# A change to a kernel

A Trainium2 kernel in raw Bass. Each change is traced through the code before it is run; then its result is given, and at the end why.

## The inputs

From the reference program:

~~~python
kernel_name = 'mk_metaformer_d1_conv_nchw128_r4_4e395d'
_drawn_inputs = setup_inputs
def setup_inputs(seed: int=0):
    np.random.seed(seed)
    _w = jnp.asarray
    def _rec_inputs():
        import jax
        import jax.numpy as jnp
        _gk = jax.random.key(seed)
        x = -7.109e-05 + 0.9999 * jax.random.normal(jax.random.fold_in(_gk, 1), (8, 32, 64, 64), jnp.float32)
        return x
    x = _rec_inputs()
    def _L0_conv_setup():
        import jax, jax.numpy as jnp
        import numpy as np
        HEADS = 4
        WS = 8
        EPS = 1e-06
        key = jax.random.key(seed)
        k1, k2, k3 = jax.random.split(key, 3)
        B, C, H, W = (8, 32, 64, 64)
        x = jax.random.normal(k1, (B, C, H, W), dtype=jnp.float32)
        norm_w = jnp.ones((C,), dtype=jnp.float32)
        norm_b = jnp.zeros((C,), dtype=jnp.float32)
        qkv_w = jax.random.normal(k2, (3 * C, C), dtype=jnp.float32) * C ** (-0.5)
        qkv_b = jnp.zeros((3 * C,), dtype=jnp.float32)
        proj_w = jax.random.normal(k3, (C, C), dtype=jnp.float32) * C ** (-0.5)
        proj_b = jnp.zeros((C,), dtype=jnp.float32)
        return {'x': x, 'norm_w': norm_w, 'norm_b': norm_b, 'qkv_w': qkv_w, 'qkv_b': qkv_b, 'proj_w': proj_w, 'proj_b': proj_b}
    _L0_conv_all = _L0_conv_setup()
    _L0_conv_in = {k: v for k, v in _L0_conv_all.items() if k in ('norm_w', 'norm_b', 'qkv_w', 'qkv_b', 'proj_w', 'proj_b')}
    del _L0_conv_all
    def _L0_ffn_setup():
        import jax, jax.numpy as jnp
        import numpy as np
        B, N, D, C, E, K = (8, 2048, 32, 32, 8, 2)
        key = jax.random.key(seed)
        k0, k1, k2 = jax.random.split(key, 3)
        x = jax.random.normal(k0, (B, N, D), dtype=jnp.float32)
        router_w = jax.random.normal(k1, (D, E), dtype=jnp.float32) * 0.05
        router_b = jnp.zeros((E,), dtype=jnp.float32)
        expert_w = jax.random.normal(k2, (E, D, C), dtype=jnp.float32) * (1.0 / np.sqrt(D))
        expert_b = jnp.zeros((E, C), dtype=jnp.float32)
        return {'x': x, 'router_w': router_w, 'router_b': router_b, 'expert_w': expert_w, 'expert_b': expert_b}
    _L0_ffn_all = _L0_ffn_setup()
    _L0_ffn_in = {k: v for k, v in _L0_ffn_all.items() if k in ('router_w', 'router_b', 'expert_w', 'expert_b')}
    del _L0_ffn_all
    return {'x': x, 'L0_conv_norm_w': _L0_conv_in['norm_w'], 'L0_conv_norm_b': _L0_conv_in['norm_b'], 'L0_conv_qkv_w': _L0_conv_in['qkv_w'], 'L0_conv_qkv_b': _L0_conv_in['qkv_b'], 'L0_conv_proj_w': _L0_conv_in['proj_w'], 'L0_conv_proj_b': _L0_conv_in['proj_b'], 'L0_ffn_router_w': _L0_ffn_in['router_w'], 'L0_ffn_router_b': _L0_ffn_in['router_b'], 'L0_ffn_expert_w': _L0_ffn_in['expert_w'], 'L0_ffn_expert_b': _L0_ffn_in['expert_b']}
def setup_inputs(seed=0):
    import zlib
    import numpy as np
    out = dict(_drawn_inputs(seed))
    spreads = {'L0_conv_norm_w': (1.0, 0.2),
     'L0_conv_norm_b': (0.0, 0.1),
     'L0_conv_qkv_b': (0.0, 0.1),
     'L0_conv_proj_b': (0.0, 0.1),
     'L0_ffn_router_b': (0.0, 0.1),
     'L0_ffn_expert_b': (0.0, 0.1)}
    factors = {}
    for name, (base, spread) in spreads.items():
        noise = np.random.default_rng([zlib.crc32(name.encode()), seed]).standard_normal(out[name].shape)
        drawn = base * np.exp(spread * noise) if base else spread * noise
        out[name] = jnp.asarray(drawn.astype(out[name].dtype))
    for name, factor in factors.items():
        out[name] = (out[name] * factor).astype(out[name].dtype)
    return out
~~~

## The kernel

This version passes the check below. Parts that the changes do not touch are left out, as marked.

~~~python
from contextlib import ExitStack
import concourse.bass as bass
from concourse import mybir
B, C, H, W = 8, 32, 64, 64
HEADS, WS, E = 4, 8, 8
D = C // HEADS
TOK = WS * WS
NW = W // WS
P = 128
IMG = P // C
GROUPS = B // IMG
CHUNK = WS * W
BANDS = H // WS
CHUNKS = GROUPS * BANDS
QUAD = 4
QUADS = CHUNKS // QUAD
PAIRS = IMG // 2
HALVES = HEADS // 2
SPLITS, SLOTS = 3, 4
# ... lines 20 to 33 left out
def metaformer_block(nc, io):
    x_v = io["x"].rearrange("(g b) c y x -> g (b c) (y x)", b=IMG)
    out_v = io["out"].rearrange("(g b) c (n y) x -> (b c) g n (y x)", b=IMG, y=WS)
    with ExitStack() as ctx:
        def sb(name, shape, dt=F32):
            return ctx.enter_context(nc.sbuf_tensor(name, shape, dt))
        def sem(name):
            return ctx.enter_context(nc.semaphore(name))
# ... lines 42 to 47 left out
        x_rep = stage[:, :].rearrange("p (s b n) -> p s b n", s=SLOTS, b=IMG)
        centred = x_win
# ... lines 50 to 53 left out
        v_cols = sb("v_cols", [P, 2, NW * IMG * HALVES, 2, 2, D])
        v_flat = v_cols[:].rearrange("p u g b n d -> p (u g b n d)")
# ... lines 56 to 62 stand in the diff
        mean_flat = sb("mean_flat", [P, PIECES * (C + 1)])
        mean_pieces = [mean_flat[:, r * C:r * C + C] for r in range(PIECES)]
# ... lines 65 to 77 left out
        gate_copy = [q_sb, k_sb]
# ... lines 79 to 87 left out
        const, at = {}, 0
# ... lines 89 to 106 left out
        psum = ctx.enter_context(nc.psum_tensor("psum", [P, 8, 512], F32))
        bank = [psum[:, i, :] for i in range(8)]
        SHARED, OUT_BANK, TURN_BANKS = 0, 1, (6, 7)
        score_banks = psum[:, 2:6, :]
        x_loaded = [sem(f"x_loaded{q}") for q in range(QUADS)]
# ... lines 112 to 121 left out
        ln1, ln2 = norm_sems("ln1"), norm_sems("ln2")
# ... lines 123 to 141 left out
        score_ps = sem("score_ps")
        max_done = sem("max_done")
        shifted_done = sem("shifted_done")
# ... lines 145 to 147 left out
        o_turned = sem("o_turned")
# ... lines 149 to 151 left out
        proj_ps = sem("proj_ps")
        proj_kept = sem("proj_kept")
# ... lines 154 to 160 stand in the diff
        rep_ps = sem("rep_ps")
        rep_done = sem("rep_done")
# ... lines 163 to 166 left out
        gate_ps = sem("gate_ps")
        scaled_done = sem("scaled_done")
        gate_copied = sem("gate_copied")
        pool_scaled = sem("pool_scaled")
        y_step = sem("y_step")
        summed = sem("summed")
# ... lines 173 to 182 stand in the diff
        def wide(k):
            return small[:, k, :].unsqueeze(2).to_broadcast([P, CHUNK // E, E])
        def g(t):
            return t.rearrange("p (g e) -> p g e", e=E)
        class Gates:
            def __init__(self, quad):
                at = [x_win[:, (quad * QUAD + k) * CHUNK:(quad * QUAD + k + 1) * CHUNK] for k in range(QUAD)]
                self.logit, self.b = at[0], at[0]
# ... lines 191 to 205 stand in the diff
        def _(sp):
            per = BANDS // QUAD
            start = CHUNK
            sp.dma_start(stage[:, 0:start], x_v[0, :, 0:start]).then_inc(x_start_loaded, 16)
            for q in range(QUADS):
                skip = start if q == 0 else 0
                sp.dma_start(stage[:, q * QUAD * CHUNK + skip:(q + 1) * QUAD * CHUNK],
# ... lines 213 to 219 stand in the diff
                                 gate_parts[32 * j:32 * j + 32, :, :]).then_inc(gates_in[j], 16)
            def repeat_tokens(c):
# ... lines 222 to 238 stand in the diff
                    repeat_tokens(c + 3)
                if c % QUAD == 2 and c // QUAD + 1 < QUADS:
                    move_gates(c // QUAD + 1)
                sp.wait_ge(summed, c + 1)
                sp.dma_start(out_v[:, c // BANDS, c % BANDS, :], out_sb[:, c % 2, :]).then_inc(stored[c % 2], 16)
            for u in range(2):
                sp.wait_ge(stored[u], CHUNKS // 2 * 16)
        @block.gpsimd
        def _(pool):
# ... lines 248 to 264 left out
            def divide(n, hf):
                pool.wait_ge(o_recip, n * 2 + (hf + 1))
                t = o_tok[:, hf, :, :]
                for p in range(PAIRS):
                    last = pool.tensor_tensor(
# ... lines 270 to 272 left out
                        .to_broadcast([P, 8, 2, D]), ALU.mult)
                last.then_inc(o_normed, 1)
            def residual(n):
                pool.wait_ge(proj_kept, n + 1 + X2)
                at = slice(n * CHUNK, n * CHUNK + CHUNK)
                pool.tensor_tensor(act_all[:, at], proj_sb[:, :], x_win[:, at], ALU.add).then_inc(x2_done, 1)
# ... lines 279 to 282 left out
                pool.wait_ge(first_half, firsts[0])
            def equal(out, a, b):
# ... lines 285 to 291 stand in the diff
                elif n in (6, 14):
                    one = pool.tensor_tensor(g(w.b), g(w.a), rank8, ALU.mult)
                elif n == 8:
                    one = equal(g(w.mask1), g(w.b), wide(best_rank))
                elif n == 9:
                    follow(pool.tensor_scalar(w.rest, w.mask1, FAR, None, ALU.mult))
                    one = pool.tensor_tensor(w.rest, w.rest, w.logit_t, ALU.add)
                elif n == 11:
                    one = pool.tensor_tensor(small[:, near, :], small[:, second, :], small[:, best, :], ALU.subtract)
                elif n == 12:
                    one = pool.tensor_tensor(small[:, gap, :], small[:, near, :], small[:, rden, :], ALU.mult)
                elif n == 13:
                    one = equal(g(w.a), g(w.rest), wide(second))
                elif n == 16:
                    one = equal(g(w.mask2), g(w.b), wide(second_rank))
                elif n == 21:
                    one = pool.tensor_tensor(g(w.a), g(w.mask1), wide(p_best), ALU.mult)
                elif n == 22:
                    one = pool.tensor_tensor(g(w.b), g(w.mask2), wide(p_second), ALU.mult)
                elif n == 23:
# ... lines 312 to 324 stand in the diff
                    if 0 <= k < 4:
                        for n in EARLY_STEPS[k][part]:
                            gates(quad, n)
            divide(0, 0)
            for m in range(1, CHUNKS):
                early(m, 0)
                divide(m - 1, 1)
                early(m, 1)
                divide(m, 0)
                residual(m - 1)
            divide(CHUNKS - 1, 1)
# ... lines 336 to 352 stand in the diff
                        early(CHUNKS, 1)
# ... lines 354 to 360 stand in the diff
        def centre(pe, sems, quad, j, source, half=None, banks=(0, 1)):
            c = quad * QUAD + j
            if half != 1:
                pe.wait_ge(sems["squared"], c + (1 + XC - len(banks)))
            one = nc.tensor.matmul(bank[banks[j % len(banks)]][:, cols(half)], const["c_centre"][:, :], source(c, half),
                                   start=True, stop=True)
            if half != 0:
                one.then_inc(sems["centred_ps"], 1)
        def variances(pe, sems, quad, at=2):
            pe.wait_ge(sems["std_ready"], quad + ONE)
            pe.wait_ge(sems["squared"], quad * QUAD + (QUAD + XC))
# ... lines 372 to 376 left out
        CENTRE_BANKS, VAR_BANK = (0, 1, 2), 7
        def first_squares(quad, j):
            return (squares if quad % 2 == 0 else probs)[:, j, :]
        def piece_variances(pe, quad):
            pe.wait_ge(ln1["std_ready"], quad + ONE)
            pe.wait_ge(ln1["squared"], quad * QUAD + (QUAD + XC))
# ... lines 383 to 387 left out
            last.then_inc(ln1["var_ps"], 1)
        def piece_spread(pe, quad):
            pe.wait_ge(ln1["rstd_ready"], quad + (1 + ONE))
            pe.wait_ge(ln1["normed"], quad * QUAD + NORMED)
            for r in range(PIECES):
                for j in range(QUAD):
# ... lines 394 to 396 left out
                    if r == PIECES - 1:
                        one.then_inc(ln1["rstd_ps"], 1)
        def square(act, sems, quad, j, target, banks=(0, 1)):
            c = quad * QUAD + j
            centred = bank[banks[j % len(banks)]]
            act.wait_ge(sems["centred_ps"], c + 1)
            nc.scalar.activation(target[:, bass.ds(c * CHUNK, CHUNK)], centred[:, :], ACT.Copy)
            if j == 0:
                act.wait_ge(sems["var_ps"], quad + ONE)
            nc.scalar.activation(squares[:, j, :], centred[:, :], ACT.Square).then_inc(sems["squared"], 1)
        def first_square(act, quad, j):
            c = quad * QUAD + j
            bank_at = bank[CENTRE_BANKS[c % 3]]
            act.wait_ge(ln1["centred_ps"], c + 1)
            nc.scalar.activation(act_all[:, bass.ds(c * CHUNK, CHUNK)], bank_at[:, :], ACT.Copy)
            if j == 0 and quad >= 2:
                act.wait_ge(ln1["var_ps"], quad - 1 + ONE)
            nc.scalar.activation(first_squares(quad, j), bank_at[:, :], ACT.Square).then_inc(ln1["squared"], 1)
        def deviations(act, sems, quad, eps, at=VAR_BANK):
            act.wait_ge(sems["var_ps"], quad + (1 + ONE))
            act.wait_ge(sems["rstd_ready"], quad + ONE)
            nc.scalar.activation(std[:, 0:PIECE], bank[at][:, 0:PIECE], ACT.Sqrt, bias=eps
                                 ).then_inc(sems["std_ready"], 1)
        def normalise(dve, sems, quad, j, target, banks):
            c = quad * QUAD + j
            at = bass.ds(c * CHUNK, CHUNK)
            dve.wait_ge(sems["rstd_ps"], c + (1 + ONE))
            nc.vector.tensor_tensor(target[:, at], target[:, at], bank[banks[j % len(banks)]][:, :],
                                    ALU.mult).then_inc(sems["normed"], 1)
        @block.tensor
        def _(pe):
# ... lines 428 to 440 left out
            def first_centre(quad, js):
                for j in js:
# ... lines 443 to 447 left out
                    if c >= 3:
                        pe.wait_ge(ln1["squared"], c - 2 + XC)
                    nc.tensor.matmul(bank[CENTRE_BANKS[c % 3]][:, :], const["c_centre"][:, :], natural(c, None),
                                     start=True, stop=True).then_inc(ln1["centred_ps"], 1)
# ... lines 452 to 463 left out
            def queries(m):
                pe.wait_ge(x_cur_ready, m + 1)
                pe.wait_ge(proj_kept, m + 1)
                nc.tensor.matmul(bank[0][:, :], const["c_wq"][:, :], x_cur[:, :],
                                 start=True, stop=True).then_inc(q_ps, 1)
# ... lines 469 to 472 left out
            def values(m):
                pe.wait_ge(k_done, m + 1)
                after_early(m - 1)
                for w in range(NW):
                    for hl in range(2):
                        last = nc.tensor.matmul(bank[SHARED][64 * hl:64 * hl + 64, w * 64:w * 64 + 64],
                                                x_cur[:, w * TOK:w * TOK + TOK], const["c_wv"][:, hl, :],
                                                start=True, stop=True)
                last.then_inc(v_ps, 1)
            def scores(m, u, hf):
# ... lines 483 to 485 left out
                pe.wait_ge(shifted_done, m * 4 + hf * 2)
# ... lines 487 to 494 left out
                last.then_inc(score_ps, 1)
            def turn(n, v):
                if v % 2 == 0:
                    pe.wait_ge(shifted_done, n * 4 + (v // 2 + 1))
# ... lines 499 to 505 left out
            def weigh(n, u, v):
# ... lines 507 to 509 left out
                if v % 4 == 0:
                    pe.wait_ge(o_turned, n * 2 + hf)
# ... lines 512 to 522 left out
            def project(n, at=SHARED):
                pe.wait_ge(o_back, n * 2 + 2)
                nc.tensor.matmul(bank[at][:, :], const["c_wp"][:, :], o_chan[:, :],
                                 start=True, stop=True).then_inc(proj_ps, 1)
            def tokens(c, half):
                at = cols(half)
                return act_all[:, bass.ds(c * CHUNK + at.start, at.stop - at.start)]
            def chunk(m, u, first=False, final=False):
                before = (m - 1, 1 - u)
                for hf in range(2):
# ... lines 533 to 535 left out
                        at, back = before, NW
                    behind = not (first and hf == 0)
# ... lines 538 to 552 stand in the diff
                        weigh(*at, back - 2)
# ... lines 554 to 559 stand in the diff
                        pe.wait_ge(regroup_ready, 2)
                        nc.tensor.matmul(bank[SHARED][:, 0:2 * P], regroup[:, :], sel_sum[:, :], start=True, stop=True)
                        nc.tensor.matmul(bank[SHARED][:, 2 * P:2 * P + 2 * C], const["c_centre"][:, :],
# ... lines 563 to 569 left out
            def router(quad, at=SHARED):
                pe.wait_ge(ln2["squared"], quad * QUAD + (QUAD + XC))
                for j in range(QUAD):
                    cols_at = (quad * QUAD + j) * CHUNK
                    last = nc.tensor.matmul(bank[at][32 * j:32 * j + 32, :], const["c_router"][:, 0, 0:C],
                                            centred[:, cols_at:cols_at + CHUNK], start=True, stop=True)
                last.then_inc(logits_ps, 1)
            def early_norm(m):
                quad, k = (m - 2) // 6, (m - 2) % 6
                if 0 <= quad < EARLY:
                    pe.wait_ge(k_done, m + 2)
                    if k < QUAD:
                        pe.wait_ge(x2_done, quad * QUAD + k + 1 + X2)
# ... lines 583 to 587 left out
            def after_early(m):
                quad, k = (m - 2) // 6, (m - 2) % 6
                if 0 <= quad < EARLY:
                    if k < QUAD:
                        pe.wait_ge(ln2["squared"], quad * QUAD + k + 1 + XC)
                    elif k == QUAD:
                        pe.wait_ge(ln2["std_ready"], quad + 1 + ONE)
# ... lines 595 to 609 left out
            def replicate(c, first_bank):
                for b in range(2):
                    rows = slice(32 * b, 32 * b + 32)
                    last = nc.tensor.matmul(bank[first_bank + b][:, :], centre_rep[rows, :],
                                            act_all[rows, c * CHUNK:c * CHUNK + CHUNK], start=True, stop=True)
                last.then_inc(rep_ps, 1)
            def gate_pair(c, eh, pair):
                if pair == 0:
                    wait_past(pe, gate_copied, c * 2 + eh)
                    wait_past(pe, scaled_done, c * 4 + (2 * eh - 1))
                else:
                    wait_past(pe, scaled_done, c * 4 + 2 * eh)
# ... lines 622 to 626 left out
                last.then_inc(gate_ps, 1)
            def experts(c, eh):
                pe.wait_ge(scaled_done, c * 4 + (2 * eh + 2))
                pe.wait_ge(pool_scaled, c * 2 + (eh + 1))
                for b in range(IMG):
                    last = nc.tensor.matmul(bank[6 + c % 2][32 * b:32 * b + 32, :], we_centred[:, eh, :],
                                            scaled[eh][:, b, :], start=False, stop=(eh == 1),
                                            skip_group_check=True)
# ... lines 635 to 658 stand in the diff
                    else:
                        variances(pe, ln2, quad, at=0)
                        router(quad, at=1)
            turn(CHUNKS - 1, NW - 2)
# ... lines 663 to 677 stand in the diff
                        pe.wait_ge(gates_in[c % QUAD], c // QUAD * 16 + 16)
                    gate_pair(c, eh, 0)
                    gate_pair(c, eh, 1)
# ... lines 681 to 686 stand in the diff
                        bias(c)
            experts(CHUNKS - 1, 1)
        @block.scalar
        def _(act):
            for sems in (ln1, ln2):
                act.sem_inc(sems["squared"], XC)
                act.sem_inc(sems["std_ready"], ONE)
            act.sem_inc(exp_done, EXP)
            act.sem_inc(proj_kept, X2)
# ... lines 696 to 701 left out
            nc.scalar.activation(std[:, 0:3], const["c_eps"][:, :], ACT.Sqrt)
            for quad in range(QUADS):
# ... lines 704 to 715 left out
            def copy_queries(m, u):
                act.wait_ge(q_ps, m + 1)
                nc.scalar.activation(q_two[:, u, :], bank[0][:, :], ACT.Identity, bias=qb_scaled[:, 0:1],
                                     scale=SCALE).then_inc(q_done, 1)
# ... lines 720 to 724 left out
            def mask_keys(m, u, h):
                if h == 0:
                    act.wait_ge(k_done, m + 1)
                one = nc.scalar.activation(k_head[:, u, h, :], k_sb[:, :], ACT.Copy,
# ... lines 729 to 731 left out
            def copy_values(m, u):
                act.wait_ge(v_ps, m + 1)
                for hl in range(2):
                    nc.scalar.activation(v_cols[64 * hl:64 * hl + 64, u, :, hl, 0, :],
                                         bank[SHARED][64 * hl:64 * hl + 64, :].rearrange("p (g d) -> p g d", d=D),
                                         ACT.Copy).then_inc(v_done, 1)
            def exps(n, w):
                act.wait_ge(turned_ps, n * NW + (w + 1 + TURNED))
                nc.scalar.activation(probs[:, w % 4, :], bank[TURN_BANKS[w % 2]][:, :], ACT.Exp).then_inc(exp_done, 1)
            def keep_projection(n):
                act.wait_ge(proj_ps, n + 1 + ONE)
                act.wait_ge(x2_done, n + X2)
                nc.scalar.activation(proj_sb[:, :], bank[SHARED][:, :], ACT.Identity, bias=proj_bias[:, 0:1]
# ... lines 745 to 770 stand in the diff
                    if k < QUAD:
                        square(act, ln2, quad, k, centred, banks=(SHARED,))
# ... lines 773 to 776 left out
            def early_gates(m, hf):
                for quad in range(EARLY):
                    k = m - (6 * quad + 8)
                    if (k, hf) == (1, 1):
                        gate_exps(quad)
# ... lines 782 to 788 stand in the diff
                    behind = not (first and hf == 0)
                    if hf == 0 and not final:
# ... lines 791 to 804 stand in the diff
                    if hf == 0 and not final:
                        mask_keys(m + 1, 1 - u, 0)
                    elif not final:
                        mask_keys(m + 1, 1 - u, 3)
                    exps(m, 4 * hf + 1)
                    if hf == 1 and not first:
# ... lines 811 to 813 left out
                    if hf == 0 and not final:
# ... lines 815 to 819 left out
            deviations(act, ln1, QUADS - 1, const["c_eps"][:, 0:1])
            act.wait_ge(x_win_ready, CHUNKS)
            copy_queries(0, 0)
# ... lines 823 to 826 left out
            copy_values(0, 0)
            instance_deviation(1)
            chunk(0, 0, first=True)
            for m in range(1, CHUNKS):
                chunk(m, m % 2, final=(m == CHUNKS - 1))
            def copy_gates(c, eh):
                act.wait_ge(gate_ps, c * 4 + (2 * eh + 1))
# ... lines 834 to 855 stand in the diff
                        if n == 0:
                            gate_exps(due)
                        else:
                            gate_copies(due, n)
                    if (c, eh) == (0, 0):
                        early_gates(CHUNKS, 1)
                    if (c, eh) == (0, 1):
                        early_gates(CHUNKS + 1, 0)
# ... lines 864 to 878 stand in the diff
                dve.wait_ge(ln1["normed"], c + (1 + NORMED))
                nc.vector.bn_stats(stats[:, bass.ds(c, 1), :].rearrange("p a s -> p (a s)"),
# ... lines 881 to 885 left out
            def instance_affine(g):
# ... lines 887 to 889 left out
                nc.vector.tensor_scalar(inst[:, 2, g:g + 1], inst[:, 1, g:g + 1], const["c_nw"][:, 0:1], None,
                                        ALU.mult).then_inc(inst_step, 1)
                dve.wait_ge(inst_step, g * 4 + 3)
                nc.vector.tensor_tensor(inst[:, 3, g:g + 1], moments[:, g, 0:1], inst[:, 2, g:g + 1],
                                        ALU.mult).then_inc(inst_step, 1)
# ... lines 895 to 897 left out
                nc.vector.tensor_scalar(inst_t[:, at], inst[:, 3, g:g + 1].to_broadcast([P, BANDS]),
                                        -1.0, const["c_nb"][:, 0:1], ALU.mult, ALU.add).then_inc(affine_ready, 1)
# ... lines 900 to 902 left out
            def reciprocals_first(quad):
                dve.wait_ge(ln1["std_ready"], quad + (1 + ONE))
                nc.vector.reciprocal(rstd_first[:, quad, :], std[:, 0:PIECE]).then_inc(ln1["rstd_ready"], 1)
            def constants():
# ... lines 907 to 916 left out
                nc.vector.tensor_copy(spread_pieces[:, :, :].rearrange("p (a r) n -> p a (r n)", a=2),
                                      psum[:, 3:5, :]).then_inc(spread_ready, 1)
# ... lines 919 to 952 left out
            def shift(m, hf, pp):
                unit = hf * 2 + pp
                dve.wait_ge(score_ps, m * 2 + (hf + 1))
# ... lines 956 to 960 left out
                nc.vector.tensor_tensor(shifted_unit[:, unit % 2, :, :, :], t,
                                        m_t.unsqueeze(3).to_broadcast([P, IMG, HEADS, TOK]),
                                        ALU.add).then_inc(shifted_done, 1)
            def divide(n, hf):
                dve.wait_ge(pv_ps, n * NW + (4 * hf + 4))
                t = o_tok[:, hf, :, :]
                nc.vector.transpose(t.rearrange("p g c -> p (g c)"), bank[OUT_BANK][:, :]).then_inc(o_turned, 1)
                dve.wait_ge(o_turned, n * 2 + (hf + 1))
                nc.vector.reciprocal(o_rden[:, hf, :], t.rearrange("p g (b n d) -> p (g b) n d", b=2, n=2)[:, :, 1, 0]
                                     ).then_inc(o_recip, 1)
            def turn_back(n, hf):
                dve.wait_ge(o_normed, n * 2 + (hf + 1))
                dve.wait_ge(proj_ps, n + ONE)
                nc.vector.transpose(o_chan[:, hf * 256:hf * 256 + 256],
                                    o_norm[:, hf, :, :].rearrange("p g c -> p (g c)")).then_inc(o_back, 1)
            def residual(n, bank_at=0):
                dve.wait_ge(proj_ps, n + 1 + ONE)
                at = bass.ds(n * CHUNK, CHUNK)
                nc.vector.scalar_tensor_tensor(out=act_all[:, at], in0=bank[bank_at][:, :], scalar=proj_bias[:, 0:1],
# ... lines 980 to 986 stand in the diff
                    one = v.transpose(w.std_t, std_two[:, quad % 2, :])
                elif n == 1:
                    one = v.reciprocal(small[:, rden, :], g(w.std_t)[:, :, 0])
                elif n == 2:
                    dve.wait_ge(raw_done, quad + 1)
                    one = v.scalar_tensor_tensor(out=w.logit, in0=std_two[:, quad % 2, :], scalar=const["c_rb"][:, 0:1],
                                                 in1=raw_logits[:, :], op0=ALU.mult, op1=ALU.add)
# ... lines 994 to 1012 left out
                elif n == 13:
                    one = v.tensor_tensor(g(w.a), g(w.rest), wide(second), ALU.is_equal)
# ... lines 1015 to 1023 left out
                elif n == 19:
                    one = v.tensor_tensor(small[:, p_best, :], small[:, near, :], small[:, rden, :], ALU.mult)
                elif n == 20:
                    one = v.tensor_tensor(small[:, p_second, :], small[:, e_gap, :], small[:, p_best, :], ALU.mult)
                elif n == 21:
                    one = v.tensor_tensor(g(w.a), g(w.mask1), wide(p_best), ALU.mult)
                elif n == 23:
# ... lines 1031 to 1037 stand in the diff
                for quad in range(EARLY):
                    for n in EARLY_STEPS.get((m - 6 * quad, hook), ()):
                        gates(quad, n)
            def chunk(m, first=False):
                for hf in range(2):
                    shift(m, hf, 0)
                    if not first:
                        turn_back(m - 1, hf)
                    shift(m, hf, 1)
                    if hf == 0 and first:
                        instance_affine(1)
                        selectors()
                    if hf == 0 and not first:
                        divide(m - 1, 1)
                        early(m, 1)
                    if hf == 1:
                        divide(m, 0)
                        if first:
                            dve.wait_ge(gate_sel_ps, 1)
                            nc.vector.tensor_copy(we_centred[:, :, :].rearrange("p a n -> p (a n)"),
                                                  bank[SHARED][:, 2 * P:2 * P + 2 * C])
                            nc.vector.tensor_copy(gate_sel[:, :], bank[SHARED][:, 0:2 * P]).then_inc(gate_sel_ready, 1)
                        early(m, 8)
            chunk(0, first=True)
            for m in range(1, CHUNKS):
                chunk(m)
            def combine(c):
                dve.wait_ge(y_step, c * 2 + 2)
                wait_past(dve, stored[c % 2], c // 2 * 16)
                nc.vector.tensor_tensor(
                    out_sb[:, c % 2, :].rearrange("p (y win x) -> p win y x", win=NW, y=WS),
                    bank[6 + c % 2][:, :].rearrange("p (win y x) -> p win y x", win=NW, y=WS),
# ... lines 1070 to 1103 stand in the diff
    f = np.float32
    eye = np.eye(IMG, dtype=f)
    w = {k[len("L0_"):]: np.asarray(v) for k, v in i.items() if k != "x"}
    qkv = w["conv_qkv_w"].reshape(3, C, C)
    qkv_b = w["conv_qkv_b"].reshape(3, C)
# ... lines 1109 to 1115 left out
    wv = np.zeros((IMG, C, 2, IMG, HALVES, D), f)
    for b in range(IMG):
        wv[b, :, :, b] = qkv[2].T.reshape(C, HALVES, 2, D).transpose(0, 2, 1, 3)
    eb = np.zeros((QUAD, IMG, E, QUAD, IMG, C), f)
# ... lines 1120 to 1168 left out
~~~

## The check

Each version is built for the chip and then run in the instruction-level simulator with its race detector on. The run must end, and the outputs must be finite and agree with the reference within bounds. A version can fail by a data race, a semaphore race, a deadlock, NaN or inf, wrong values, a read of memory that it has not written, or a refusal by the build. The simulator fills memory that was never written with NaN and refuses most reads of bytes that still belong to an earlier tile. The race detector takes semaphore waits and drains, with what follows from them, as order. Queue order serves between TensorE's matmuls and transposes, except in the row-tile case below; on another engine it does not order a compute instruction's write after an earlier compute instruction's read, whatever the distance. It also counts as data races, when nothing orders them, two engines on one PSUM bank and 32-partition quadrant, reads included; two matmuls from different row tiles of one tiling mode into one bank and quadrant; and two Pool instructions in which different Q7 cores both read or both write the same 16 partitions, the cores being counted from each operand's start partition. A wait on an engine's compute instruction covers its earlier compute instructions. Most reads of SBUF or PSUM bytes last written under another tensor's name are refused, padding included.

## Change 1, to the kernel above

~~~diff
--- before.py
+++ after.py
@@ -56,7 +56,8 @@
         squares = sb("squares", [P, QUAD, CHUNK])
         probs = sb("probs", [P, 4, CHUNK])
         scaled = [shifted, probs]
-        std = sb("std", [P, CHUNK])
+        std_pair = sb("std_pair", [P, 2, CHUNK])
+        std = std_pair[:, 0, :]
         std_two = sb("std_two", [P, 2, CHUNK])
         raw_logits = sb("raw_logits", [P, CHUNK])
         rstd_first = sb("rstd_first", [P, QUADS, PIECE])
@@ -154,7 +155,7 @@
         x2_done = sem("x2_done")
         first_half = sem("first_half")
         logits_ps = sem("logits_ps")
-        gate_step = sem("gate_step")
+        gate_step = [sem(f"gate_step{q}") for q in range(QUADS)]
         gate_exp = sem("gate_exp")
         gates_in = [sem(f"gates_in{j}") for j in range(QUAD)]
         reps_in = [sem(f"reps_in{k}") for k in range(SLOTS)]
@@ -173,10 +174,18 @@
         stored = [sem(f"stored{u}") for u in range(2)]
         XC, NORMED, X2, TURNED, EXP, ONE = 2, 4, 3, 2, 2, 1
         GATE_OPS = 30
-        ACT_STEPS = (25, 27)
-        POOL_STEPS = (6, 14, 22, 26, 28, 29)
         EARLY = 2
         REP_FIRST = 2
+        def slot(c):
+            return (c + 1) % SLOTS
+        def repeated(c):
+            first = 4 * IMG if slot(c) in (slot(0), slot(1)) else 8
+            return 16 * (first + c // SLOTS * 8)
+        def wait_tokens(engine, c, images):
+            if c < REP_FIRST or images == 2:
+                engine.wait_ge(reps_in[slot(c)], repeated(c))
+            if c >= REP_FIRST:
+                engine.wait_ge(rep_done, (c - REP_FIRST) * 2 + images)
         def wait_past(engine, s, n):
             if n > 0:
                 engine.wait_ge(s, n)
@@ -191,15 +200,15 @@
                 self.logit_t, self.mask2 = at[1], at[1]
                 self.a, self.sum = at[2], at[2]
                 self.mask1 = at[3]
-                self.std_t, self.rest = std[:, :], std[:, :]
+                self.std_t, self.rest = std_pair[:, quad % 2, :], std_pair[:, quad % 2, :]
         spaces = [Gates(quad) for quad in range(QUADS)]
         best, second, best_rank, second_rank, gap, e_gap, total, p_best, p_second, rden, near = range(11)
         rank8 = const["c_rank"][:, :].unsqueeze(1).to_broadcast([P, CHUNK // E, E])
         def late_half(quad, h):
-            return 2 * QUAD * (quad - EARLY) + 6 + h
+            return 2 * QUAD * (quad - EARLY) + 4 + h
         LATE_POOL = [[] for _ in range(2 * CHUNKS)]
         for quad in range(EARLY, QUADS):
-            for h, n in ((1, 6), (3, 14), (5, 22), (7, 26), (8, 28), (8, 29)):
+            for h, n in ((1, 6), (4, 14), (6, 22), (7, 23), (8, 26), (8, 27), (9, 29)):
                 LATE_POOL[late_half(quad, h)] += [(quad, n)]
         block = ctx.enter_context(nc.Block())
         @block.sync
@@ -213,7 +222,7 @@
                              x_v[q // per, :, (q % per) * QUAD * CHUNK + skip:(q % per + 1) * QUAD * CHUNK]
                              ).then_inc(x_loaded[q], 16)
             def move_gates(quad):
-                sp.wait_ge(gate_step, quad * GATE_OPS + (GATE_OPS - 1 + ONE))
+                sp.wait_ge(gate_step[quad], GATE_OPS + ONE)
                 for j in range(QUAD):
                     at = (quad % 2 * QUAD + j) * CHUNK
                     sp.dma_start(gate_rows[:, at:at + CHUNK],
@@ -222,17 +231,17 @@
                 sp.wait_ge(x2_done, c + 1 + X2)
                 if c >= SLOTS:
                     sp.wait_ge(y_step, (c - SLOTS) * 2 + 2)
-                elif c >= 2:
-                    sp.wait_ge(score_ps, (CHUNKS - SLOTS + c) * 2 + 2)
-                for b in range(2, IMG):
+                elif c >= 1:
+                    sp.wait_ge(score_ps, min(CHUNKS - 2 + c, CHUNKS) * 2)
+                for b in range(0 if c < REP_FIRST else 2, IMG):
                     for e in range(4):
-                        sp.dma_start(x_rep[C * e:C * e + C, c % SLOTS, b, :],
+                        sp.dma_start(x_rep[C * e:C * e + C, slot(c), b, :],
                                      act_all[C * b:C * b + C, c * CHUNK:c * CHUNK + CHUNK]
-                                     ).then_inc(reps_in[c % SLOTS], 16)
-            for c in range(2):
-                repeat_tokens(c)
+                                     ).then_inc(reps_in[slot(c)], 16)
+            repeat_tokens(0)
             sp.wait_ge(filled, 4)
             move_gates(0)
+            repeat_tokens(1)
             repeat_tokens(2)
             for c in range(CHUNKS):
                 if c + 3 < CHUNKS:
@@ -285,7 +294,7 @@
                 follow(pool.tensor_tensor(out, a, b, ALU.subtract))
                 return pool.tensor_scalar(out, out, 0.0, None, ALU.is_equal)
             def gates(quad, n):
-                pool.wait_ge(gate_step, quad * GATE_OPS + (n + ONE))
+                pool.wait_ge(gate_step[quad], n + ONE)
                 w = spaces[quad]
                 if n == 5:
                     one = equal(g(w.a), g(w.logit_t), wide(best))
@@ -312,13 +321,13 @@
                     one = pool.tensor_tensor(w.sum, w.a, w.b, ALU.add)
                 elif n == 26:
                     one = pool.tensor_tensor(w.a, w.rest, gate_parts[:, 0, :], ALU.subtract)
-                elif n == 28:
+                elif n == 29:
                     one = pool.tensor_tensor(gate_parts[:, 2, :], w.a, gate_parts[:, 1, :], ALU.subtract)
                 else:
                     one = pool.tensor_tensor(gate_f32[:, quad % 2 * CHUNK:(quad % 2 + 1) * CHUNK], w.rest,
                                              std_two[:, quad % 2, :], ALU.mult)
-                one.then_inc(gate_step, 1)
-            EARLY_STEPS = (((5, 6), (8, 9)), ((11, 12, 13, 14), (16,)), ((21, 22, 23), (26,)), ((28, 29), ()))
+                one.then_inc(gate_step[quad], 1)
+            EARLY_STEPS = (((5, 6), (8, 9)), ((11, 12, 13, 14), (16,)), ((21, 22, 23), (26, 27)), ((29,), ()))
             def early(m, part):
                 for quad in range(EARLY):
                     k = m - (6 * quad + 8)
@@ -336,17 +345,17 @@
             early(CHUNKS, 0)
             def scale(c, eh):
                 if eh == 0:
-                    pool.wait_ge(rep_done, c * 2 + 1)
+                    wait_tokens(pool, c, 1)
                 pool.wait_ge(gate_copied, c * 2 + (eh + 1))
                 wait_past(pool, y_step, c * 2 + eh - 1)
-                pool.tensor_tensor(scaled[eh][:, 0, :], x_rep[:, c % SLOTS, 0, :], gate_copy[eh][:, :],
+                pool.tensor_tensor(scaled[eh][:, 0, :], x_rep[:, slot(c), 0, :], gate_copy[eh][:, :],
                                    ALU.mult).then_inc(pool_scaled, 1)
             for c in range(CHUNKS):
                 for eh in range(2):
                     h = 2 * c + eh
                     late = [(q, n) for q, n in LATE_POOL[h]]
                     for quad, n in late:
-                        if n in (14, 22):
+                        if n == 23:
                             gates(quad, n)
                     scale(c, eh)
                     if h == 0:
@@ -354,7 +363,7 @@
                     if h == 1:
                         early(CHUNKS + 1, 0)
                     for quad, n in late:
-                        if n not in (14, 22):
+                        if n != 23:
                             gates(quad, n)
         def cols(half):
             return slice(0, CHUNK) if half is None else slice(half * CHUNK // 2, (half + 1) * CHUNK // 2)
@@ -538,15 +547,20 @@
                     if behind:
                         turn(at[0], back - 2)
                         weigh(*at, back - 4)
-                    if not final:
-                        if hf == 0:
-                            queries(m + 1)
-                        else:
-                            values(m + 1)
+                    if final and hf == 0:
+                        pe.wait_ge(proj_kept, m + 1)
+                        pe.wait_ge(x2_done, EARLY * QUAD + 2 + X2)
+                        centre(pe, ln2, EARLY, 0, tokens, banks=(SHARED,))
+                    elif hf == 0:
+                        queries(m + 1)
+                    elif not final:
+                        values(m + 1)
                     if behind:
                         turn(at[0], back - 1)
                         weigh(*at, back - 3)
-                    if hf == 0 and not final:
+                    if final and hf == 0:
+                        centre(pe, ln2, EARLY, 1, tokens, banks=(SHARED,))
+                    elif hf == 0:
                         keys(m + 1)
                     turn(m, 4 * hf)
                     if behind:
@@ -554,6 +568,8 @@
                     if hf == 1 and not first:
                         if not final:
                             pe.wait_ge(v_done, m * 2 + 4)
+                        else:
+                            pe.wait_ge(ln2["squared"], EARLY * QUAD + 2 + XC)
                         project(m - 1)
                     if hf == 1 and first:
                         pe.wait_ge(v_done, m * 2 + 4)
@@ -635,24 +651,31 @@
                 last.then_inc(y_step, 1)
             def bias(c):
                 wait_past(pe, summed, c - 1)
+                if c == 1:
+                    pe.wait_ge(x2_done, CHUNKS + X2)
                 quad = c // QUAD
-                pe.wait_ge(gate_step, quad * GATE_OPS + (GATE_OPS + ONE))
+                pe.wait_ge(gate_step[quad], GATE_OPS + ONE)
                 nc.tensor.matmul(bank[6 + c % 2][:, :], const["c_eb"][:, c % QUAD, :],
                                  gate_f32[:, quad % 2 * CHUNK:(quad % 2 + 1) * CHUNK],
                                  start=True, stop=False, skip_group_check=True)
             def side(c, eh):
-                quad, k, ahead = c // QUAD + 2, c % QUAD, c + REP_FIRST
+                quad, k, ahead = (c + 1) // QUAD + EARLY, (c + 1) % QUAD, c + REP_FIRST
                 if eh == 0 and ahead < CHUNKS:
-                    pe.wait_ge(x2_done, CHUNKS + X2)
-                    if quad < QUADS:
-                        if 1 <= k <= 2:
+                    if k == 0:
+                        quad, k = quad - 1, QUAD
+                    if c == 0:
+                        pe.wait_ge(o_turned, CHUNKS * 2)
+                    elif quad < QUADS:
+                        if k <= 2:
                             pe.wait_ge(ln2["squared"], quad * QUAD + 2 * k + XC)
                         elif k == 3:
                             pe.wait_ge(ln2["std_ready"], quad + (1 + ONE))
                             pe.wait_ge(raw_done, quad + 1)
                     replicate(ahead, 0)
                 if eh == 1 and quad < QUADS and k < 3:
-                    pe.wait_ge(rep_done, ahead * 2 + 2)
+                    if c == 0:
+                        pe.wait_ge(x2_done, CHUNKS - 1 + X2)
+                    pe.wait_ge(rep_done, c * 2 + 2)
                     if k < 2:
                         centre(pe, ln2, quad, 2 * k, tokens)
                         centre(pe, ln2, quad, 2 * k + 1, tokens)
@@ -663,15 +686,11 @@
             weigh(CHUNKS - 1, 1, NW - 4)
             turn(CHUNKS - 1, NW - 1)
             weigh(CHUNKS - 1, 1, NW - 3)
-            pe.wait_ge(shifted_done, CHUNKS * 4)
-            replicate(0, 2)
-            replicate(1, 4)
             weigh(CHUNKS - 1, 1, NW - 2)
             weigh(CHUNKS - 1, 1, NW - 1)
-            project(CHUNKS - 1, at=OUT_BANK)
+            pe.wait_ge(shifted_done, CHUNKS * 4)
             pe.wait_ge(proj_kept, CHUNKS - 1 + X2)
             pe.wait_ge(exp_done, CHUNKS * NW + EXP)
-            pe.wait_ge(rep_done, REP_FIRST * 2)
             for c in range(CHUNKS):
                 for eh in range(2):
                     if eh == 0:
@@ -681,6 +700,8 @@
                     side(c, eh)
                     if eh == 1:
                         experts(c, 0)
+                        if c == 0:
+                            project(CHUNKS - 1, at=TURN_BANKS[1])
                     else:
                         if c >= 1:
                             experts(c - 1, 1)
@@ -745,26 +766,28 @@
                                      ).then_inc(proj_kept, 1)
             def token_deviations(quad):
                 act.wait_ge(ln2["var_ps"], quad + (1 + ONE))
-                wait_past(act, gate_step, (quad - 1) * GATE_OPS + ONE if quad >= 2 else 0)
+                if quad >= 2:
+                    act.wait_ge(gate_step[quad - 2], GATE_OPS + ONE)
                 nc.scalar.activation(std_two[:, quad % 2, :], bank[SHARED][:, :], ACT.Sqrt,
                                      bias=const["c_eps"][:, 1:2]).then_inc(ln2["std_ready"], 1)
             def gate_exps(quad):
-                act.wait_ge(gate_step, quad * GATE_OPS + (13 + ONE))
+                act.wait_ge(gate_step[quad], 13 + ONE)
                 nc.scalar.activation(small[:, e_gap, :], small[:, gap, :], ACT.Exp).then_inc(gate_exp, 1)
             def keep_logits(quad, at=SHARED):
                 act.wait_ge(logits_ps, quad + 1)
-                wait_past(act, gate_step, (quad - 1) * GATE_OPS + (3 + ONE) if quad >= 1 else 0)
+                if quad >= 1:
+                    act.wait_ge(gate_step[quad - 1], 3 + ONE)
                 nc.scalar.activation(raw_logits[:, :], bank[at][:, :], ACT.Copy).then_inc(raw_done, 1)
             def gate_copies(quad, step):
-                act.wait_ge(gate_step, quad * GATE_OPS + (step + ONE))
+                act.wait_ge(gate_step[quad], step + ONE)
                 if step == 25 and quad > 0:
                     for j in range(QUAD):
                         act.wait_ge(gates_in[j], quad * 16)
                 if step == 25:
                     one = nc.scalar.activation(gate_parts[:, 0, :], spaces[quad].rest, ACT.Copy)
-                if step == 27:
+                if step == 28:
                     one = nc.scalar.activation(gate_parts[:, 1, :], spaces[quad].a, ACT.Copy)
-                one.then_inc(gate_step, 1)
+                one.then_inc(gate_step[quad], 1)
             def early_norm(m):
                 quad, k = (m - 2) // 6, (m - 2) % 6
                 if 0 <= quad < EARLY:
@@ -782,7 +805,7 @@
                     if (k, hf) == (2, 1):
                         gate_copies(quad, 25)
                     if (k, hf) == (3, 0):
-                        gate_copies(quad, 27)
+                        gate_copies(quad, 28)
             def chunk(m, u, first=False, final=False):
                 for hf in range(2):
                     n, back = (m, 4) if hf == 1 else (m - 1, NW)
@@ -791,14 +814,17 @@
                         current(m + 1)
                     if behind:
                         exps(n, back - 2)
-                    if not final:
-                        if hf == 0:
-                            copy_queries(m + 1, 1 - u)
-                        else:
-                            copy_values(m + 1, 1 - u)
+                    if final and hf == 0:
+                        square(act, ln2, EARLY, 0, centred, banks=(SHARED,))
+                    elif hf == 0:
+                        copy_queries(m + 1, 1 - u)
+                    elif not final:
+                        copy_values(m + 1, 1 - u)
                     if behind:
                         exps(n, back - 1)
-                    if hf == 0 and not final:
+                    if final and hf == 0:
+                        square(act, ln2, EARLY, 1, centred, banks=(SHARED,))
+                    elif hf == 0:
                         copy_keys(m + 1)
                     early_gates(m, hf)
                     exps(m, 4 * hf)
@@ -834,22 +860,20 @@
                 wait_past(act, pool_scaled, c * 2 + eh - 1)
                 nc.scalar.activation(gate_copy[eh][:, :], bank[2][:, :], ACT.Copy).then_inc(gate_copied, 1)
             def keep_tokens(c, first_bank):
-                act.wait_ge(rep_ps, c + 1)
+                act.wait_ge(rep_ps, c + 1 - REP_FIRST)
                 wait_past(act, y_step, (c - SLOTS) * 2 + 2)
                 for b in range(2):
-                    nc.scalar.activation(x_rep[:, c % SLOTS, b, :], bank[first_bank + b][:, :], ACT.Copy
+                    nc.scalar.activation(x_rep[:, slot(c), b, :], bank[first_bank + b][:, :], ACT.Copy
                                          ).then_inc(rep_done, 1)
             exps(CHUNKS - 1, NW - 2)
             exps(CHUNKS - 1, NW - 1)
-            keep_tokens(0, 2)
-            keep_tokens(1, 4)
             late_act = {}
             for quad in range(EARLY, QUADS):
-                for h, n in ((3, 0), (6, 25), (8, 27)):
+                for h, n in ((4, 0), (8, 25), (9, 28)):
                     late_act[late_half(quad, h)] = (quad, n)
             for c in range(CHUNKS):
                 for eh in range(2):
-                    quad, h = c // QUAD + EARLY, c % QUAD * 2 + eh
+                    quad, k = (c + 1) // QUAD + EARLY, (c + 1) % QUAD
                     copy_gates(c, eh)
                     if c * 2 + eh in late_act:
                         due, n = late_act[c * 2 + eh]
@@ -864,15 +888,15 @@
                     if eh == 0 and c + REP_FIRST < CHUNKS:
                         keep_tokens(c + REP_FIRST, 0)
                     if eh == 1 and quad < QUADS:
-                        if h < QUAD:
-                            square(act, ln2, quad, h - 1, centred)
-                            square(act, ln2, quad, h, centred)
-                        elif h == 5:
+                        if k < 2:
+                            square(act, ln2, quad, 2 * k, centred)
+                            square(act, ln2, quad, 2 * k + 1, centred)
+                        elif k == 2:
                             token_deviations(quad)
                             keep_logits(quad, at=1)
         @block.vector
         def _(dve):
-            for s, k in ((ln1["normed"], NORMED), (x2_done, X2), (gate_step, ONE),
+            for s, k in ((ln1["normed"], NORMED), (x2_done, X2), *((one, ONE) for one in gate_step),
                          (ln1["rstd_ready"], ONE)):
                 dve.sem_inc(s, k)
             def statistics(c):
@@ -980,7 +1004,7 @@
                                                in1=x_win[:, at], op0=ALU.add, op1=ALU.add).then_inc(x2_done, 1)
             v = nc.vector
             def gates(quad, n):
-                dve.wait_ge(gate_step, quad * GATE_OPS + (n + ONE))
+                dve.wait_ge(gate_step[quad], n + ONE)
                 w = spaces[quad]
                 if n == 0:
                     dve.wait_ge(ln2["std_ready"], quad + (1 + ONE))
@@ -1031,7 +1055,7 @@
                     one = v.tensor_tensor(w.sum, w.a, w.b, ALU.add)
                 elif n == 24:
                     one = v.transpose(w.rest, w.sum)
-                one.then_inc(gate_step, 1)
+                one.then_inc(gate_step[quad], 1)
             EARLY_STEPS = {(6, 8): (0, 1), (7, 8): (2, 3, 4), (8, 1): (7,), (8, 8): (10,), (9, 1): (15,),
                            (9, 8): (17, 18, 19, 20), (10, 1): (24,)}
             def early(m, hook):
@@ -1070,34 +1094,33 @@
                     act_all[:, c * CHUNK:c * CHUNK + CHUNK].rearrange("p (win y x) -> p win y x", win=NW, y=WS),
                     ALU.add).then_inc(summed, 1)
             divide(CHUNKS - 1, 1)
-            turn_back(CHUNKS - 1, 0)
-            turn_back(CHUNKS - 1, 1)
-            dve.wait_ge(x2_done, CHUNKS - 1 + X2)
-            residual(CHUNKS - 1, bank_at=OUT_BANK)
-            SLOT_STEPS = ((0, 1), (2, 3), (4, 5), (7,), (8,), (9, 10), (11, 12, 13), (), (15, 16),
-                          (17, 18, 19, 20), (21,), (), (23, 24), (), (), ())
-            def steps(c, slot):
-                quad, at = (c - 3) // QUAD + EARLY, (c - 3) % QUAD * 4 + slot
+            HALF_STEPS = ((0, 1, 2), (3, 4, 5), (7, 8), (9, 10, 11, 12), (13,), (15, 16), (17, 18, 19, 20, 21), (24,))
+            def steps(c, eh):
+                quad, at = (c - 2) // QUAD + EARLY, (c - 2) % QUAD * 2 + eh
                 if EARLY <= quad < QUADS:
-                    for n in SLOT_STEPS[at]:
+                    for n in HALF_STEPS[at]:
                         gates(quad, n)
             for c in range(CHUNKS):
-                dve.wait_ge(rep_done, c * 2 + 2)
-                dve.wait_ge(reps_in[c % SLOTS], (c // SLOTS + 1) * 8 * 16)
+                wait_tokens(dve, c, 2)
                 for eh in range(2):
                     wait_past(dve, y_step, c * 2 + eh - 1)
                     dve.wait_ge(gate_ps, c * 4 + (2 * eh + 1))
-                    nc.vector.tensor_tensor(scaled[eh][:, 1, :], x_rep[:, c % SLOTS, 1, :], bank[3][:, :],
+                    nc.vector.tensor_tensor(scaled[eh][:, 1, :], x_rep[:, slot(c), 1, :], bank[3][:, :],
+                                            ALU.mult).then_inc(scaled_done, 1)
+                    dve.wait_ge(gate_ps, c * 4 + (2 * eh + 2))
+                    nc.vector.tensor_tensor(scaled[eh][:, 2:4, :], x_rep[:, slot(c), 2:4, :], psum[:, 4:6, :],
                                             ALU.mult).then_inc(scaled_done, 1)
                     if (c, eh) == (0, 0):
-                        early(CHUNKS, 1)
-                    steps(c, 2 * eh)
-                    dve.wait_ge(gate_ps, c * 4 + (2 * eh + 2))
-                    nc.vector.tensor_tensor(scaled[eh][:, 2:4, :], x_rep[:, c % SLOTS, 2:4, :], psum[:, 4:6, :],
-                                            ALU.mult).then_inc(scaled_done, 1)
+                        turn_back(CHUNKS - 1, 0)
+                        turn_back(CHUNKS - 1, 1)
+                    if (c, eh) == (0, 1):
+                        dve.wait_ge(x2_done, CHUNKS - 1 + X2)
+                        residual(CHUNKS - 1, bank_at=TURN_BANKS[1])
                     if eh == 0 and c >= 1:
                         combine(c - 1)
-                    steps(c, 2 * eh + 1)
+                    if (c, eh) == (0, 0):
+                        early(CHUNKS, 1)
+                    steps(c, eh)
             combine(CHUNKS - 1)
 def _layout(i):
     import numpy as np
~~~

### Trace

1. Hunks in order.
- `std` becomes plane 0 of `std_pair`; `std_t` and `rest` use plane `quad % 2`.
- `gate_step` becomes one semaphore per quad.
- `slot(c)`, `repeated`, `wait_tokens` rotate the `x_rep` slots. DMAs now fill all four images of chunks 0 and 1.
- `late_half`, `LATE_POOL`, `HALF_STEPS` and `late_act` are retimed. Steps 27, 28 and 29 change meaning or engine.
- `move_gates` waits for all 30 steps. The order of the first SP moves changes.
- In the final chunk's first half PE runs `centre` of chunks 8 and 9 in bank 0, and ACT squares them.
- `bias`, `side` and the tail: `replicate(0/1)` disappear, `project(15)` moves to bank 7 inside chunk 0, and the DVE `turn_back`/`residual(15)` move there too.
- ACT waits are rewritten for the per-quad semaphores; `keep_tokens` counts from `REP_FIRST`.

2. Do the per-quad gate counts close? Each semaphore starts at 1 (DVE `sem_inc(s, k)`), and step n waits n+1. Thirty increments give 31, and `move_gates` and `bias` wait `GATE_OPS + ONE` = 31. Step 26 writes `w.a`, 27 (the `else` branch) writes `gate_f32`, 28 (ACT) copies `w.a`, and 29 writes `gate_parts[:, 2]`. Each is written before it is read, so the numbering is sound.

3. Can the late schedule deadlock? For quad 2, `late_half(2, h)` = 4+h, and DVE starts at c=2, eh=0, which is half 4.
- DVE half 4: 0, 1, 2; half 5: 3, 4, 5; Pool half 5: 6.
- DVE half 6: 7, 8; half 7: 9 to 12. ACT half 8: the exponential, which waits 14, that is steps 0 to 12.
- DVE half 8: 13; Pool half 8: 14; DVE half 9: 15, 16; half 10: 17 to 21; Pool half 10: 22.
- Pool half 11: 23 before `scale`; DVE half 11: 24 at its end.
- ACT half 12: 25; Pool half 12: 26, 27; ACT half 13: 28; Pool half 13: 29.

Half 13 is c=6. SP reaches `move_gates(2)` at c=6, after `repeat_tokens(9)`, and chunk 6's own copies were issued at c=3. No cycle appears. Quad 3 is the same, eight halves later.

4. Slots. `slot(0)`=1, `slot(1)`=2, `slot(2)`=3, `slot(3)`=0. Chunk 0 issues 4·4=16 DMAs, 256 counts; `repeated(0)` = 16·16 = 256. Chunk 4 in the same slot needs 384 = 16·24. Chunk 2 needs 128 = 16·8. Reuse waits `y_step` (c-4)*2+2, after both expert halves. Chunk 1 waits `score_ps` 30, and chunks 2 and 3 wait 32. Slot 2 formerly waited 30 and slot 3 waited 32, so those limits are kept by slot. What lies in the first two images of slot 1 is in left-out lines, so that question stays open.

5. `replicate(ahead, 0)` with ahead = c+2: `rep_ps` reaches c+1, and `keep_tokens(c+2)` waits (c+2)+1-2 = c+1. Before `side(0, 0)` PE waits `o_turned` 32, so DVE has finished reading bank 1. `side(0, 1)` waits `rep_done` 2 before `centre` rewrites banks 0 and 1. Those counts agree.

6. `project(15)` in bank 7: `exp_done` CHUNKS*NW+EXP was awaited, so the ACT reads of bank 7 are over. It waits `o_back` 32; DVE gives that after the two multiplies of (0, 0), which need only gate pairs already issued. `bias(1)` is the next writer of bank 7 and waits `x2_done` 16+3, the last residual. Both ends hold.

7. Final chunk, m=15, hf=0, bank 0. PE waits `proj_kept, m + 1` = 16 and `x2_done` 8+2+3 = 13, then `centre` writes bank 0. Who read bank 0 last? `project(m - 1)` runs in hf=1, so chunk 14 ran `project(13)` into SHARED, which `keep_projection(13)` reads on ACT. `proj_kept` starts at X2=3 (`act.sem_inc(proj_kept, X2)`), so projection 13 kept means 3+14 = 17.
The replaced code agrees. `queries(m + 1)` called from chunk m waits (m+1)+1 = m+2, which would be 17 here. A middle trip: chunk 8 calls `queries(9)`, waits 10, seven projections kept, 0 to 6, and chunk 7 had issued `project(6)`. The new value 16 shows only projections 0 to 12 kept.

8. Does some other wait order keep 13 before the new matmul?
- `centre` waits `squared` 8+2 = 10: eight squares from the early quads, all older. `x2_done` 13 is residuals 0 to 9; residual 13 would need 17.
- `turn(14, 6)` and `weigh(14, 4)` come just before. They need `shifted_done` 60, `o_turned` 29 and, by bank or slot reuse, `exps(14, 4)`. ACT runs `exps(m, 4)` and `exps(m, 5)` before its `hf == 1 and not first` block, whose body is left out and is the place that fits `keep_projection`.
- `o_turned` 29 is DVE `divide(14, 0)`, which rests on `pv_ps` for v 0 to 3 and thus on older exponentials.
- Key masks for chunk 15 stand before that ACT block too. Pool `residual(13)` follows `divide(14, 0)` on Pool, and PE awaits nothing from it.

ACT's own order puts `square` after keep 13, but this does not hold PE's write back. `centre(8)` can write bank 0 while ACT still reads projection 13. It is both a write after an unordered read and two engines on one bank and quadrant, which the Trainium skill's PSUM page calls a collision that needs a semaphore by bank and quadrant.

9. The rest of that chunk: `centre(9)` waits `squared` 11, that is square 8 done. `project(14)` waits 8+2+2 = 12, both squares done. Only the first write is short.

10. Weighing: the gate schedule, token slots and bank 7 tail close on the printed lines. The one fault found is the `proj_kept` wait one short in the final chunk, where no printed wait covers the missing read. The forecast is a data race on PSUM bank 0 between PE `centre` and ACT `keep_projection(13)`. The remaining doubt is a left-out wait in `scores`, `turn` or `weigh`, and the left-out layout of `stage`.

Verdict before the run: it fails with a data race (chance of passing: 30 in 100).

### Result

The version failed with a data race.

~~~text
PsumBankConflict: PSUM bank conflict (core 0): PE WRITE(psum) and the earlier Activation READ(psum) both use PSUM bank 0, partitions 0-31, and nothing orders them: the earlier instruction is Activation instruction #342 and engine PE is only synchronized with Activation instructions through #340.
Prior Instruction I-5179 : ACT Activation wait:S[x2_done]>=16 out=[dt.float32@proj_sb_set:[[512, 128], [1, 512]]] in=[dt.float32@psum_set:[[4096, 128], [1, 512]], dt.float32@proj_bias_set:[[1, 128], [1, 1]], 1, 0] func=ActivationFunctionType.Identity  update:S[proj_kept]++1
Current Instruction I-3823 :  PE Matmult wait:S[ln2_squared]>=10 out=[dt.float32@psum_set:[[4096, 128], [1, 512]]] in=[dt.float32@act_all_set+4096:[[8192, 128], [1, 512]], dt.float32@weights_sb_set:[[2426, 128], [1, 128]]] start_tensor_calc=True stop_tensor_calc=True tile_size=(128, 128) tile_position=(0, 0)  update:S[ln2_centred_ps]++1
~~~

## Trying a fix

Steps 7 and 8 found this fault: ACT's `x2_done` wait of 16 identifies `keep_projection(13)`, and PE's `squared` wait of 10 identifies `centre` of chunk 8. The final branch must await `m + 2` = 17 on `proj_kept`; `queries(m + 1)` already does.

~~~diff
--- before.py
+++ after.py
@@ -549,5 +549,5 @@
                         weigh(*at, back - 4)
                     if final and hf == 0:
-                        pe.wait_ge(proj_kept, m + 1)
+                        pe.wait_ge(proj_kept, m + 2)
                         pe.wait_ge(x2_done, EARLY * QUAD + 2 + X2)
                         centre(pe, ln2, EARLY, 0, tokens, banks=(SHARED,))
~~~

At m = 15 the wait becomes 17, which is the initial 3 plus projections 0 to 13, so the bank 0 read has ended before the first matmul. PE issued `project(13)` in chunk 14, and residual 12, which its keep awaits, needs nothing later, so no new deadlock appears. A second fault in the rearranged tail or in the left-out layout of `stage` could still show, but the printed counts there agree. Chance of passing: 80 in 100.

The patched version passed the check.

The run confirms that with `m + 2` the race is gone and no second fault shows; the patched version was not run on a chip. The patch cures the fault: PE now waits for the read of projection 13. It gives up the overlap of that read with the first `centre` and with what PE issues after it, and the centring stays in the final chunk. The place where ACT calls `keep_projection(13)` is in left-out lines, so the argument against a deadlock rested on them; the pass shows that this call needs nothing behind the new wait.

## Why change 1 failed

The deciding rule, in the check and in the Trainium skill's PSUM page, is that two engines on one bank and quadrant need an order. Before the change, the call that wrote bank 0 at this place of the first half was `queries(m + 1)`, whose own argument made the guard `m + 2`, and the final chunk skipped it. That page says the hardware does not arbitrate and colliding reads mostly return wrong data, so results on a chip could be wrong.

The trace in hindsight. Steps 7 and 8 decided it and hold. One detail in step 5 is misplaced: the `o_turned` wait of 32 stands inside `side(0, 0)`, before its `replicate`, not before the call; its conclusion holds. Step 6 says that the multiplies of (0, 0) need only gate pairs; `wait_tokens(dve, c, 2)` also makes them wait for the copied images of chunk 0, which come from SP and need none of the PE work after that point, so its conclusion holds too. Step 8 rested on left-out lines: the body of ACT's `hf == 1 and not first` block and the waits in `turn` and `weigh`. The message settles that none of those waits covers the read. The left-out layout of `stage`, doubted in steps 4 and 10, raised no fault in the simulator in the patched version. The trace named no second fault, and the run showed none.

To carry over. When new work takes over a PSUM bank in a place where another call used to wait, find the last access to that bank by each other engine and count the guard up to it from the semaphore's starting value. The replaced call's guard is a check on that count only with its own argument put in: `queries(m + 1)` with `m + 1` inside means `m + 2`.
